# A change to a kernel

A Trainium2 kernel in raw Bass. Each change is traced through the code before it is run; then its result is given, and at the end why.

## The inputs

From the reference program:

~~~python
kernel_name = 'mk_decoder_postln_d1_seqx_r8_77d78c'
~~~

The reference program's inputs, by name, type and shape:

~~~text
x: float32 [64, 128, 128]
ctx_1024: float32 [64, 77, 128]
L0_attn_W_in: float32 [128, 512]
L0_attn_conv_w: float32 [256, 4]
L0_attn_conv_b: float32 [256]
L0_attn_W_x: float32 [256, 96]
L0_attn_W_dt: float32 [64, 256]
L0_attn_b_dt: float32 [256]
L0_attn_A_log: float32 [256, 16]
L0_attn_D: float32 [256]
L0_attn_W_out: float32 [256, 128]
L0_xattn_Wq: float32 [128, 128]
L0_xattn_Wk: float32 [128, 128]
L0_xattn_Wv: float32 [128, 128]
L0_xattn_gru_wih: float32 [384, 128]
L0_xattn_gru_whh: float32 [384, 128]
L0_xattn_gru_bih: float32 [384]
L0_xattn_gru_bhh: float32 [384]
L0_xattn_slot_norm_w: float32 [128]
L0_xattn_input_norm_w: float32 [128]
L0_ffn_Wr: float32 [128, 8]
L0_ffn_br: float32 [8]
L0_ffn_W1: float32 [8, 128, 512]
L0_ffn_W2: float32 [8, 512, 128]
~~~

## The kernel

This version passes the check below. Parts that the changes do not touch are left out, as marked.

~~~python
from contextlib import ExitStack
import concourse.bass as bass
from concourse import mybir
ALU = mybir.AluOpType
ACT = mybir.ActivationFunctionType
F32 = mybir.dt.float32
BF16 = mybir.dt.bfloat16
I32 = mybir.dt.int32
AX_X = mybir.AxisListType.X
P = 128
GB = 4
T = GB * P
# ... lines 13 to 19 left out
def after(count_per_group, k, g):
    return g * count_per_group + (k + 1)
def need(eng, sem, value):
    if isinstance(value, int) and value <= 0:
        return
    eng.wait_ge(sem, value)
# ... lines 26 to 28 left out
def places(nc, stage):
    def sb(name, shape, dt=F32):
        return stage.enter_context(nc.sbuf_tensor(name, shape, dt))
    def psum(name, shape, dt=F32):
        return stage.enter_context(nc.psum_tensor(name, shape, dt))
    def sem(name):
        return stage.enter_context(nc.semaphore(name))
    return sb, psum, sem
def build_program(nc, t, out):
# ... lines 38 to 40 left out
    NS = t["L0_attn_A_log"].shape[1]
    R = t["L0_attn_W_dt"].shape[0]
    C = DI // P
    NG = B // GB
    NT = B * L
    assert L == P and D == P and C == 2 and R + 2 * NS == 96 and T == 512 and NG % 2 == 0
    NE = t["L0_ffn_Wr"].shape[1]
    xs = nc.dram_tensor("sorted_x", [NE * NT + SPARE, XROW], F32).ap()
    with ExitStack() as stack:
        ident = stack.enter_context(nc.sbuf_tensor("ident", [P, P], F32))
# ... lines 51 to 60 left out
        with ExitStack() as first_two:
            M = ctx_in.shape[1]
# ... lines 63 to 69 left out
            with ExitStack() as stage:
                mamba_stage(nc, t, *places(nc, stage), x1T, ident, made, NG, NS, C, R)
            with ExitStack() as stage:
                slot_stage(nc, t, *places(nc, stage), x1T, ident, made, xs, pieces, base, base_start, e_index, NG)
        with ExitStack() as stage:
            expert_stage(nc, t, *places(nc, stage), ident, xs, pieces, base, base_start, e_index, out)
def mamba_stage(nc, t, sb, psum, sem, x1T, ident, made, NG, NS, C, R):
# ... lines 77 to 84 stand in the diff
    SLOTS = 4
    M = t["ctx_1024"].shape[1]
    SCALE = float(P) ** -0.5
    whhT, kq_rows, vw_rows, kq_stored, vw_stored = made
    w_in = sb("w_in", [P, 4 * P])
    w_conv = sb("w_conv", [P, KW, C * P])
# ... lines 91 to 94 left out
    a_neg = sb("a_neg", [P, C, NS])
# ... lines 96 to 101 left out
    eps_col = sb("eps_col", [P, 1])
    x_tok = sb("x_tok", [P, GB, P])
    xdbl = sb("xdbl", [XW, T])
    xb = sb("xb", [P, 2, C, T])
    sz = sb("sz", [P, GB, C * P])
    relu = sb("relu", [P, C, T])
# ... lines 108 to 114 stand in the diff
    state = sb("state", [P, RING, C, T])
    hc = sb("hc", [P, RING, C, T])
    conv_row = hc[:, 1].rearrange("p c t -> p (c t)").rearrange("p (f k) -> p f k", k=KW)
    early = hc[:, 2:4].rearrange("p r c t -> p (r c t)")
    wq, wk, wv = (early[:, k * P:(k + 1) * P] for k in range(3))
    wih, whh, wihT = (early[:, 3 * (k + 1) * P:3 * (k + 2) * P] for k in range(3))
# ... lines 121 to 130 left out
    cent = sb("cent", [P, T])
    sq = sb("sq", [P, T])
    lnv = sq
    bc_dram = nc.dram_tensor("bc_rows", [2, 2, NS, T], F32).ap()
    ps_misc = [psum(f"ps_misc{i}", [P, T]) for i in range(2)]
# ... lines 136 to 144 left out
    b_loaded = [sem(f"b_loaded{s}") for s in range(len(POOL_FEEDS))]
    c_loaded = [sem(f"c_loaded{s}") for s in range(SLOTS)]
    misc_full = sem("misc_full")
    tail_full = sem("tail_full")
    act_pre = sem("act_pre")
    act_tail = sem("act_tail")
    z_full = sem("z_full")
    z_gated = sem("z_gated")
    yt_full = sem("yt_full")
# ... lines 154 to 159 stand in the diff
    state_ready = sem("state_ready")
    hc_ready = sem("hc_ready")
    y_added = sem("y_added")
    yz_ready = sem("yz_ready")
    x1_ready = sem("x1_ready")
    sp_passed = sem("sp_passed")
    pool_done = sem("pool_done")
    s_loaded = sem("s_loaded")
    s_made = sem("s_made")
    s_copied = sem("s_copied")
    ctx_loaded = sem("rows_loaded")
    u_full = sem("unit_full")
# ... lines 172 to 189 stand in the diff
    def apre(name, g):
        return after(len(ACT_PRE), ACT_PRE.index(name), g)
    def atail(name, g):
        return after(len(ACT_TAIL), ACT_TAIL.index(name), g)
    def ppre(name, g):
        return after(len(POOL_PRE), POOL_PRE.index(name), g)
    def unit(name, g):
        return after(len(UNITS), UNITS.index(name), g)
    def fed_count(feeds, g, n):
        return g * len(feeds) + len([m for m in feeds if m <= n])
    def c_value(g, n):
        return (g * 2 + n // 2 // SLOTS + 1) * 16
    def op_bank(g, n, c):
# ... lines 203 to 208 stand in the diff
    def over_c(ap):
        return ap.rearrange("p (o t) -> p o t", o=1).broadcast_to([P, C, T])
    def x_slot(g):
        return x1T[:, bass.ds(g * T, T)]
    block = nc.Block()
    blk = block.__enter__()
    @blk.sync
    def _(sp):
        sp.dma_start(x_tok[:], xv[:, 0]).then_inc(x_loaded, 16)
        for dst, src in [
            (w_in[:], t["L0_attn_W_in"]),
            (conv_row.rearrange("p c k -> p (c k)"), t["L0_attn_conv_w"].rearrange("(o c) k -> o (c k)", o=1).broadcast_to([P, C * P * KW])),
# ... lines 221 to 224 left out
            (a_neg[:], t["L0_attn_A_log"].rearrange("(c p) n -> p c n", p=P)),
# ... lines 226 to 237 left out
        def load_ctx(g):
            need(sp, u_full, unit("P", g - 1))
            sp.dma_start(ctx[:], t["ctx_1024"][g * GB:(g + 1) * GB].rearrange("b m d -> m b d")).then_inc(ctx_loaded, 16)
        def store_kq(g):
            sp.wait_ge(u_read, unit("K", g))
            sp.dma_start(kq_rows[g], kq_out[:]).then_inc(kq_stored, 16)
        def store_vw(g):
            sp.wait_ge(u_read, unit("V1", g))
            sp.dma_start(vw_rows[g, 0:2 * P].rearrange("(k p) f -> p k f", p=P), vw_out[:, 0:2]).then_inc(vw_stored, 16)
            sp.wait_ge(u_read, unit("V2", g))
            sp.dma_start(vw_rows[g, 2 * P:GB * M], vw_out[0:UNIT_ROWS[2], 2]).then_inc(vw_stored, 16)
        load_ctx(0)
        def store_rows(g, par):
            sp.wait_ge(act_pre, apre("dbl", g))
# ... lines 252 to 266 left out
        sp.wait_ge(misc_full, misc("xT", 0))
# ... lines 268 to 272 left out
        def group(g, par, first, last):
            if g + 2 < NG:
                sp.wait_ge(misc_full, misc("xT", g + 1))
# ... lines 276 to 295 left out
    def _(pool):
        pool.memset(ident[:], 0.0).then_inc(consts_pool, 1)
# ... lines 298 to 302 left out
        def prepare(g, par, name):
            if name == "dt":
                pool.wait_ge(act_pre, apre("ln", g))
                pool.tensor_tensor(dt[:, par], relu[:], softp[:], ALU.add).then_inc(pool_pre, 1)
            if name == "dtx":
                need(pool, pool_pre, ppre("dt", g))
                pool.wait_ge(act_pre, apre("xb1", g))
                pool.tensor_tensor(dtx[:, par], dt[:, par], xb[:, par], ALU.mult).then_inc(pool_pre, 1)
            if name == "first":
                pool.wait_ge(pool_pre, ppre("dtx", g))
                pool.sem_inc(pool_done, 1)
                pool.memset(dt[:, par].rearrange("p c (b l) -> p (c b) l", l=P)[:, :, 0:1], HUGE).then_inc(pool_pre, 1)
        def feed(g, par, n):
            s = POOL_FEEDS.index(n)
            pool.wait_ge(b_loaded[s], g * 16 + 16)
            if s == 0:
                pool.wait_ge(pool_pre, ppre("dtx", g))
            need(pool, state_ready, after(U, n * C + C - 1, g) - RING * C)
            pool.tensor_tensor(inp[:, n % RING], dtx[:, par], over_c(b_rows[:, s]), ALU.mult).then_inc(pool_fed, 1)
# ... lines 322 to 324 left out
        def group(g, par, first, last):
            for n in range(NS):
                slot = n // 2 % SLOTS
                pool.wait_ge(state_ready, after(U, n * C + C - 1, g))
                need(pool, y_added, after(NS, n, g) - RING)
                pool.wait_ge(c_loaded[slot], c_value(g, n))
                if first and n == 1:
                    pool.wait_ge(w_scaled, KW)
                if first and n == 2:
                    pool.wait_ge(s_made, 4)
                pool.tensor_tensor(hc[:, n % RING], state[:, n % RING], over_c(c_rows[:, slot, n % 2]), ALU.mult).then_inc(hc_ready, 1)
# ... lines 336 to 344 left out
    def _(act):
        act.wait_ge(w_loaded, 16 * NW)
        act.preload_act_table_set("natural_log_exp_and_others")
        act.activation(a_neg[:], a_neg[:], ACT.Exp).then_inc(a_ready, 1)
        act.wait_ge(a_ready, 1)
        act.mul(a_neg[:], a_neg[:], -1.0).then_inc(a_ready, 1)
        act.wait_ge(a_ready, 2)
        act.wait_ge(consts_pool, 4)
        act.wait_ge(w_scaled, KW)
        def prepare(g, par, name):
            c = int(name[-1]) if name[-1] in "01" else 0
            if name == "xT":
                act.wait_ge(misc_full, misc("xT", g))
                act.copy(x_slot(g), ps_misc[BANK["xT"]][:]).then_inc(act_pre, 1)
            if name in ("xb0", "xb1"):
                if c == 0:
                    need(act, y_added, after(NS, 0, g - 2))
                    need(act, pool_pre, ppre("dtx", g - 2))
                act.wait_ge(misc_full, misc(name, g))
                act.activation(xb[:, par, c], ps_misc[BANK[name]][:], ACT.Silu, bias=conv_b[:, c:c + 1]).then_inc(act_pre, 1)
            if name == "dbl":
                act.wait_ge(misc_full, misc("dbl", g))
                need(act, bc_stored, 16 * g)
                act.copy(xdbl[:], ps_misc[BANK["dbl"]][0:XW]).then_inc(act_pre, 1)
            if name == "BT":
                act.wait_ge(misc_full, misc("BT", g))
                need(act, dve_fed, fed_count(DVE_FEEDS, g - 1, -1))
                act.copy(b_tok[:, par], ps_misc[BANK["BT"]][:, 0:GB * XW].rearrange("p (b w) -> p b w", w=XW)[:, :, R:R + NS]).then_inc(act_pre, 1)
            if name in ("relu0", "relu1"):
                act.wait_ge(misc_full, misc(f"dt{c}", g))
                need(act, pool_pre, ppre("dt", g - 1))
                act.activation(relu[:, c], ps_misc[BANK[f"dt{c}"]][:], ACT.Relu, bias=b_dt[:, c:c + 1]).then_inc(act_pre, 1)
            if name in ("abs0", "abs1"):
                act.activation(softp[:, c], ps_misc[BANK[f"dt{c}"]][:], ACT.Abs, bias=b_dt[:, c:c + 1]).then_inc(act_pre, 1)
            if name == "exp":
                act.wait_ge(act_pre, apre("abs1", g))
                act.activation(softp[:], softp[:], ACT.Exp, scale=-1.0).then_inc(act_pre, 1)
# ... lines 382 to 387 stand in the diff
                act.wait_ge(z_full, after(2, k, g))
                act.activation(sz[:, 2 * k:2 * k + 2].rearrange("p b f -> p (b f)"), ps_misc[BANK[f"z{k}"]][:], ACT.Silu).then_inc(z_gated, 1)
        def turned(g, c):
            act.wait_ge(yt_full, after(C, c, g))
            if c == 0:
                need(act, tail_full, after(2, 0, g - 1))
            act.copy(yzT[:, c], ps_misc[BANK[f"y{c}"]][:]).then_inc(yt_read, 1)
        def centred(g):
            act.wait_ge(tail_full, after(2, 0, g))
            need(act, x1_ready, g)
            act.copy(cent[:], ps_misc[BANK["out"]][:]).then_inc(act_tail, 1)
            act.activation(sq[:], ps_misc[BANK["out"]][:], ACT.Square).then_inc(act_tail, 1)
        def log_variance(g):
            act.wait_ge(tail_full, after(2, 1, g))
# ... lines 402 to 408 stand in the diff
            if name == "P":
                act.copy(ctxT[:], bank[:, 0:GB * M]).then_inc(u_read, 1)
            elif name == "K":
                need(act, kq_stored, 16 * g)
                act.activation(kq_out[:], bank[:, 0:GB * M], ACT.Copy, scale=w_slot[:, 0:1]).then_inc(u_read, 1)
            else:
                k = int(name[1])
                need(act, vw_stored, 32 * g)
                act.copy(vw_out[0:UNIT_ROWS[k], k], bank[0:UNIT_ROWS[k], 0:3 * P]).then_inc(u_read, 1)
# ... lines 418 to 425 stand in the diff
        prepare(0, 0, "xb1")
        act.preload_act_table_set("natural_log_exp_and_others")
        for name in ("dbl", "BT", "relu0", "abs0", "relu1", "abs1", "exp", "ln"):
            prepare(0, 0, name)
        act.wait_ge(s_loaded, 16 * 7)
        act.mul(w_slot[:], w_slot[:], SCALE).then_inc(s_copied, 1)
        act.wait_ge(s_made, 1)
        act.copy(wihT, ps_y[:, 0:2].rearrange("p b c d -> p (b c d)")[:, 0:3 * P]).then_inc(s_copied, 1)
        act.wait_ge(s_made, 2)
        act.copy(whhT[:], ps_y[:, 2:4].rearrange("p b c d -> p (b c d)")[:, 0:3 * P]).then_inc(s_copied, 1)
        act.wait_ge(s_made, 3)
        act.activation(kq_w[:], ps_op[2][:, 0:P], ACT.Copy, scale=w_input[:, 0:1]).then_inc(s_copied, 1)
        act.wait_ge(s_made, 4)
        act.activation(vw_w[:], ps_op[1][:, 0:3 * P], ACT.Copy, scale=w_input[:, 0:1]).then_inc(s_copied, 1)
# ... lines 440 to 452 stand in the diff
                        prepare(g + 1, 1 - par, "xb0")
# ... lines 454 to 473 stand in the diff
        centred(NG - 1)
        log_variance(NG - 1)
        root(NG - 1)
    @blk.vector
    def _(dve):
        dve.wait_ge(w_loaded, 16 * NW)
        dve.wait_ge(consts_pool, 4)
        for k in range(KW):
            dve.tensor_tensor(w_conv[:, k], w_in[:, 0:C * P], conv_row[:, :, k], ALU.mult).then_inc(w_scaled, 1)
        dve.tensor_scalar_add(centre[:], ident[:], -1.0 / P).then_inc(w_scaled, 1)
        for c in range(C):
            dve.tensor_scalar(d_diag[:, c], ident[:], d_col[:, c:c + 1], None, ALU.mult).then_inc(w_scaled, 1)
        dve.wait_ge(w_scaled, KW + 3)
        dve.tensor_reduce(w_mean[:], w_out[:], AX_X, ALU.add).then_inc(w_scaled, 1)
        dve.wait_ge(w_scaled, KW + 4)
        dve.tensor_scalar_mul(w_mean[:], w_mean[:], 1.0 / P).then_inc(w_scaled, 1)
        dve.wait_ge(w_scaled, KW + 5)
        for c in range(C):
            dve.tensor_scalar(w_out[:, c], w_out[:, c], w_mean[:, c:c + 1], None, ALU.subtract).then_inc(w_scaled, 1)
        def gated(g):
            dve.wait_ge(y_added, after(NS, NS - 1, g))
            need(dve, tail_full, after(2, 0, g - 1))
            dve.wait_ge(z_gated, after(2, 1, g))
            dve.tensor_tensor(yz[:].rearrange("p b c d -> p (b c d)"), ps_y[:].rearrange("p b c d -> p (b c d)"),
# ... lines 498 to 504 stand in the diff
            dve.wait_ge(b_spread, fed_count(DVE_FEEDS, g, n))
            need(dve, state_ready, after(U, n * C + C - 1, g) - RING * C)
            dve.tensor_tensor(inp[:, n % RING], dtx[:, par], over_c(ps_b[:]), ALU.mult).then_inc(dve_fed, 1)
# ... lines 508 to 519 stand in the diff
                if n + 1 in DVE_FEEDS:
                    feed(g, par, n + 1)
                elif n == NS - 1 and not last:
                    feed(g + 1, 1 - par, 0)
                scan(g, par, n, 0)
                scan(g, par, n, 1)
                if not first and n == 3:
                    gated(g - 1)
                if not first and n == 12:
                    normed(g - 1)
        over_groups(group)
        gated(NG - 1)
        normed(NG - 1)
    @blk.tensor
# ... lines 534 to 545 stand in the diff
                c = int(name[2])
# ... lines 547 to 555 stand in the diff
                for c in range(C):
                    ins = pe.matmul(bank[0:XW], w_x[:, c], xb[:, par, c], start=c == 0, stop=c == C - 1)
            if name == "BT":
                pe.wait_ge(act_pre, apre("dbl", g))
                for b in range(GB):
                    ins = pe.transpose(bank[:, b * XW:(b + 1) * XW], xdbl[:, b * P:(b + 1) * P], ident[0:XW, 0:XW])
            if name in ("dt0", "dt1"):
                c = int(name[2])
# ... lines 564 to 573 stand in the diff
                pe.wait_ge(act_pre, apre(f"xb{k}", g + 1))
# ... lines 575 to 589 stand in the diff
            else:
                pe.wait_ge(yt_read, after(C, 0, g))
            for b in range(GB):
                ins = pe.transpose(ps_misc[BANK[f"y{c}"]][:, b * P:(b + 1) * P], yz[:, b, c], ident[:])
# ... lines 594 to 610 stand in the diff
            bank = ps_misc[BANK[name]]
            if name == "P":
                pe.wait_ge(ctx_loaded, 16 * g + 16)
                if last:
                    pe.wait_ge(z_gated, after(2, 1, g))
                else:
                    pe.wait_ge(act_pre, apre("abs1", g + 1))
                for b in range(GB):
# ... lines 619 to 625 stand in the diff
                pe.wait_ge(u_read, unit(UNITS[UNITS.index(name) - 1], g))
                ins = pe.matmul(bank[0:UNIT_ROWS[k], 0:3 * P], ctxT[:, k * P:k * P + UNIT_ROWS[k]], vw_w[:], start=True, stop=True)
            ins.then_inc(u_full, 1)
        def start_y(g, par):
            need(pe, yz_ready, g)
            for b in range(GB):
                for c in range(C):
                    pe.matmul(ps_y[:, b, c], xb[:, par, c, b * P:(b + 1) * P], d_diag[:, c], start=b % 2 == 0 and c == 0, stop=False, skip_group_check=True)
        def add_y(g, par, n):
            pe.wait_ge(hc_ready, after(NS, n, g))
            for b in range(GB):
                for c in range(C):
                    ins = pe.matmul(ps_y[:, b, c], hc[:, n % RING, c, b * P:(b + 1) * P], ident[:], start=False, stop=n == NS - 1,
                                    is_transpose=True, skip_group_check=True)
            ins.then_inc(y_added, 1)
        def spread_b(g, par, n):
            if n == 0:
                pe.wait_ge(act_pre, apre("BT", g))
            need(pe, dve_fed, fed_count(DVE_FEEDS, g, n) - 1)
# ... lines 645 to 654 stand in the diff
        for j, w in enumerate((wih, whh)):
            for k in range(3):
                ins = pe.transpose(ps_y[:, 2 * j:2 * j + 2].rearrange("p b c d -> p (b c) d")[:, k], w[:, k * P:(k + 1) * P], ident[:])
            ins.then_inc(s_made, 1)
        pe.matmul(ps_op[2][:, 0:P], wk, wq, start=True, stop=True).then_inc(s_made, 1)
# ... lines 660 to 704 stand in the diff
ITERS = 3
def slot_stage(nc, t, sb, psum, sem, x1T, ident, made, xs, pieces, base, base_start, e_index, NG):
    M = t["ctx_1024"].shape[1]
    NQ = NG // 2
    SCALE = float(P) ** -0.5
    RING = 8
# ... lines 711 to 720 left out
    place_of = {unit: n for n, unit in enumerate(units)}
# ... lines 722 to 744 left out
    sq = [sb(f"sq{k}", [P, T]) for k in range(2)]
# ... lines 746 to 755 left out
    at = [sb(f"at{k}", [M, T]) for k in range(2)]
# ... lines 757 to 778 left out
    which = [sb(f"which{k}", [P, GB]) for k in range(FOUR)]
# ... lines 780 to 827 left out
    u_read = sem("u_read")
# ... lines 829 to 950 left out
    def _(pool):
# ... lines 952 to 979 left out
        def root(n):
            pool.wait_ge(meaned, n + 1)
            pool.tensor_tensor(rs[n % 2][:], ms[n % 2][:], m_half[:], ALU.pow).then_inc(rooted, 1)
        def halve(n):
            wait_h(pool, n)
            need(pool, state_made, ev(STATE, "keep", n - 2))
            pool.tensor_scalar(half[n % 2][:], h_in(n), 0.5, None, ALU.mult).then_inc(halved, 1)
        def residual(g):
            hold(pool, state_made, ev(STATE, "h", place_of[g, ITERS - 1]), passed2[1])
            need(pool, u_full, g - 1)
            pool.tensor_tensor(res2[g % 2][:], h[g % RING][:], x1T[:, g * T:(g + 1) * T], ALU.add).then_inc(summed, 1)
        def over_e(ap):
            return ap.rearrange("p (b o) -> p b o", o=1).broadcast_to([P, GB, NE])
        def logits(g):
# ... lines 994 to 999 left out
            pool.tensor_tensor(lg[k][:], tok[k][:, :, P:], over_e(rstd2[k][:]), ALU.mult).then_inc(logits_made, 1)
            hold(pool, logits_made, ev(LOGITS, "scaled", g), passed2[1])
            pool.tensor_tensor(lg[k][:], lg[k][:], b_r[:].rearrange("p (o e) -> p o e", o=1).broadcast_to([P, GB, NE]), ALU.add).then_inc(logits_made, 1)
# ... lines 1003 to 1012 left out
        def labels(g):
            k = g % 2
            hold(pool, choice_made, ev(CHOICE, "top", g), passed2[1])
            pool.tensor_scalar(row[k][:, :, P], top[g % FOUR][:], 0.5, 0.5, ALU.mult, ALU.add).then_inc(labels_made, 1)
# ... lines 1017 to 1019 left out
        def last_labels(g):
            k, r = g % 2, kept_row(g)
            hold(pool, choice_made, ev(CHOICE, "top", g), passed2[1])
            pool.tensor_scalar(row[r][:, :, P], top[g % FOUR][:], 0.5, 0.5, ALU.mult, ALU.add).then_inc(last_rows[k], 1)
# ... lines 1024 to 1070 left out
    def _(act):
        def sum_ctx(g, batches):
# ... lines 1073 to 1075 left out
            for b in batches:
                act.activation(ctx_sq[:, k, b], ctx[:, k, b], ACT.Square, scale=SCALE, accum_out=ctx_ss[:, k, b:b + 1]).then_inc(ctx_sumsq[k], 1)
        def square(n):
            wait_h(act, n)
            need(act, ssq_full, n - 1)
            act.activation(sq[n % 2][:], h_in(n), ACT.Square).then_inc(squared, 1)
        def copy_scores(n):
            act.wait_ge(scores_full, n + 1)
            act.copy(sc[n % 2][:], ps_s[0:M]).then_inc(scored, 1)
        def exps(n):
# ... lines 1086 to 1088 left out
            for b in range(GB):
                act.activation(ex[p][0:M, b * P:(b + 1) * P], sc[p][:, b * P:(b + 1) * P], ACT.Exp,
                               bias=nmx[p][:, b:b + 1], scale=ctx_r[:, g % RING, b:b + 1], accum_out=se[p][:, b:b + 1]).then_inc(exped, 1)
        def gate_hn(n):
            act.wait_ge(hn_full, n + 1)
            need(act, reset_done, n)
            act.activation(hnb[:], ps_hn[:], ACT.Identity, bias=bias[:, 2:3], scale=0.5).then_inc(hn_read, 1)
        def gate_r(n):
            act.wait_ge(r_full, n + 1)
            act.activation(tr[:], ps_r[:], ACT.Tanh, bias=bias[:, 0:1], scale=0.5).then_inc(r_read, 1)
        def gate_z(n):
            act.wait_ge(z_full, n + 1)
            need(act, state_made, ev(STATE, "mix", n - 1))
            act.activation(tz[:], ps_z[:], ACT.Tanh, bias=bias[:, 1:2], scale=0.5).then_inc(z_read, 1)
# ... lines 1103 to 1105 left out
        def read_u(g, part):
            act.wait_ge(u_full, g + 1)
            need(act, rows_done, g - FOUR + 1)
            bank = ps_u if part == 0 else ps_rs
            act.copy(tok[g % FOUR][:, 2 * part:2 * part + 2].rearrange("p b d -> p (b d)"), bank[:, 0:2 * (P + NE)]).then_inc(u_read, 1)
        def route_tanh(g):
# ... lines 1112 to 1115 left out
            act.activation(route[g % FOUR][:], lg[g % FOUR][:], ACT.Tanh, scale=0.5).then_inc(routed, 1)
# ... lines 1117 to 1151 left out
    def _(dve):
# ... lines 1153 to 1155 left out
        def maxima(n):
# ... lines 1157 to 1160 left out
            dve.tensor_tensor(sc[p][:], sc[p][:], ps_rs[0:M], ALU.mult).then_inc(maxima_made, 1)
# ... lines 1162 to 1166 left out
            dve.scalar_tensor_tensor(nmx[p][:], mx[p][:], -1.0, ctx_r[:, g % RING], ALU.mult, ALU.mult).then_inc(maxima_made, 1)
        def normaliser(n):
# ... lines 1169 to 1173 left out
            dve.tensor_tensor(rser[p][:], rse[p][0:M], ctx_r[:, g % RING], ALU.mult).then_inc(inverse_made, 1)
# ... lines 1175 to 1185 left out
        def reset(n):
            dve.wait_ge(hn_read, n + 1)
            dve.wait_ge(r_read, n + 1)
            dve.scalar_tensor_tensor(rh[:], tr[:], 1.0, hnb[:], ALU.add, ALU.mult).then_inc(reset_done, 1)
        def new_in(n):
            dve.wait_ge(reset_done, n + 1)
            dve.wait_ge(xn_full, n + 1)
            dve.tensor_tensor(pre[:], rh[:], ps_xn[:], ALU.add).then_inc(pre_done, 1)
        def kept(n):
            dve.wait_ge(z_read, n + 1)
            dve.wait_ge(halved, n + 1)
            dve.scalar_tensor_tensor(keep[:], tz[:], 1.0, half[n % 2][:], ALU.add, ALU.mult).then_inc(state_made, 1)
        def mixed(n):
            dve.wait_ge(new_read, n + 1)
            dve.scalar_tensor_tensor(mix[:], tz[:], 1.0, nn[:], ALU.subtract, ALU.mult).then_inc(state_made, 1)
        def new_h(n):
# ... lines 1202 to 1205 left out
            dve.scalar_tensor_tensor(h[g % RING][:], mix[:], -0.5, keep[:], ALU.mult, ALU.add).then_inc(state_made, 1)
        def end_residual(g):
            dve.wait_ge(u_full, g - 1)
            dve.wait_ge(state_made, ev(STATE, "h", place_of[g, ITERS - 1]))
            dve.tensor_tensor(res2[g % 2][:], h[g % RING][:], x1T[:, g * T:(g + 1) * T], ALU.add).then_inc(end_summed, 1)
        def statistics(g):
            k = g % FOUR
            dve.wait_ge(u_read, 2 * g + 2)
# ... lines 1214 to 1228 left out
        def end_scaled(g):
            k = g % FOUR
            dve.wait_ge(end_rooted, g - END + 1)
            dve.tensor_tensor(lg[k][:], tok[k][:, :, P:], over_e(rstd2[k][:]), ALU.mult).then_inc(end_logits, 1)
            hold(dve, end_logits, ev(END_LOGITS, "scaled", g - END), passed2[0])
            dve.tensor_tensor(lg[k][:], lg[k][:], over_b(b_r[:]), ALU.add).then_inc(end_logits, 1)
# ... lines 1235 to 1244 left out
        def highest(g):
# ... lines 1246 to 1251 left out
            dve.scalar_tensor_tensor(cand[k][:], cand[k][:], float(NE), over_b(e_index[:]), ALU.mult, ALU.add).then_inc(choice_made, 1)
            hold(dve, choice_made, ev(CHOICE, "cand", g), passed2[0])
            dve.tensor_reduce(which[k][:], cand[k][:], AX_X, ALU.min).then_inc(choice_made, 1)
        def chosen_expert(g):
# ... lines 1256 to 1260 left out
            dve.tensor_tensor_scan(upto[k][:].rearrange(flat), carry[:].rearrange(flat), hot[k][:].rearrange(flat), 0.0, ALU.mult, ALU.add).then_inc(choice_made, 1)
        def ranks(g):
# ... lines 1263 to 1266 left out
            dve.tensor_tensor(place[k][:], ranked, base[:].rearrange("p (e o) -> p e o", o=1).broadcast_to([P, NE, GB]), ALU.add).then_inc(ranks_made, 1)
# ... lines 1268 to 1338 left out
    def _(pe):
        made_u = [0]
        made_counts = [0]
        def make_u(g, n):
# ... lines 1343 to 1350 left out
            for b in range(GB):
                at_col = (b % 2) * (P + NE)
                bank = ps_u if b < 2 else ps_rs
# ... lines 1354 to 1460 left out
def expert_stage(nc, t, sb, psum, sem, ident, xs, pieces, base, base_start, e_index, out):
# ... lines 1462 to 1563 left out
    def _(pool):
# ... lines 1565 to 1574 left out
        def root(j, buf, pair):
            pool.wait_ge(veps_done, pair + 1)
            w = width(j)
            pool.tensor_tensor(rstd3[:, buf:buf + w], veps3[:, buf:buf + w], m_half3[:, 0:w], ALU.pow).then_inc(rooted3, 1)
# ... lines 1579 to 1592 left out
    def _(act):
# ... lines 1594 to 1600 left out
        def tile(j, buf, turn, half):
# ... lines 1602 to 1608 left out
            if within(j, 5):
                last, last_turn = earlier(buf, turn, 5)
# ... lines 1611 to 1613 left out
    def _(dve):
# ... lines 1615 to 1670 left out
        def tile(j, buf, turn, half):
# ... lines 1672 to 1675 left out
            if within(j, 3):
                last, last_turn = earlier(buf, turn, 3)
# ... lines 1678 to 1738 left out
~~~

## The check

Each version is built for the chip and then run in the instruction-level simulator with its race detector on. The run must end, and the outputs must be finite and agree with the reference within bounds. A version can fail by a data race, a semaphore race, a deadlock, NaN or inf, wrong values, a read of memory that it has not written, or a refusal by the build. The simulator fills memory that was never written with NaN and refuses most reads of bytes that still belong to an earlier tile.

## Change 1, to the kernel above

~~~diff
--- before.py
+++ after.py
@@ -77,8 +77,12 @@
     KW = t["L0_attn_conv_w"].shape[1]
     XW = R + 2 * NS
     U = NS * C
-    POOL_FEEDS = [1, 6, 9, 13]
-    DVE_FEEDS = [n for n in range(NS) if n not in POOL_FEEDS]
+    SIDE = [3, 6, 7, 11, 14]
+    POOL_FEEDS = [1, 5, 9]
+    DVE_FEEDS = [n for n in range(NS) if n not in POOL_FEEDS and n not in SIDE]
+    DIRECT = [n for n in range(NS) if n not in SIDE]
+    EARLY = {6: 2, 7: 4}
+    SCALED = {0: 3, 2: 6, 3: 7, 7: 11, 12: 14}
     RING = 4
     OPS = 3
     PAIRS = NS // 2
@@ -108,7 +112,10 @@
     softp = sb("softp", [P, C, T])
     dt = sb("dt", [P, 2, C, T])
     dtx = sb("dtx", [P, 2, C, T])
+    dtxT = sb("dtxT", [P, GB, C, P])
     b_tok = sb("b_tok", [P, 2, GB, NS])
+    inpT = sb("inpT", [P, 2, GB, C * P])
+    da_side = sb("da_side", [P, 2, C, T])
     b_rows = sb("b_rows", [P, len(POOL_FEEDS), T])
     c_rows = sb("c_rows", [P, SLOTS, 2, T])
     inp = sb("inp", [P, RING, C, T])
@@ -154,6 +161,9 @@
     yt_read = sem("yt_read")
     pool_pre = sem("pool_pre")
     da_ready = sem("da_ready")
+    side_da = sem("side_da")
+    side_scaled = sem("side_scaled")
+    side_full = sem("side_full")
     b_spread = sem("b_spread")
     dve_fed = sem("dve_fed")
     pool_fed = sem("pool_fed")
@@ -172,18 +182,20 @@
     u_read = sem("unit_read")
     xv = t["x"].rearrange("(g b) l d -> l g b d", b=GB)
     NW = 9
-    MISC_PRE = ["xT", "xb0", "xb1", "dbl", "BT", "dt0", "dt1"]
+    MISC_PRE = ["xT", "xb0", "xb1", "dbl", "BT", "dt0", "dt1", "t0", "t1"]
     UNITS = ["P", "K", "V0", "V1", "V2"]
     UNIT_ROWS = [min(P, GB * M - k * P) for k in range(3)]
-    PE_UNIT = {9: "P", 10: "K", 11: "V0", 12: "V1", 13: "V2"}
-    ACT_UNIT = {10: "P", 11: "K", 12: "V0", 13: "V1", 14: "V2"}
     BANK = {"P": 1, "K": 0, "V0": 0, "V1": 0, "V2": 0, "xT": 1, "z0": 0, "z1": 1, "xb0": 0, "xb1": 1, "dbl": 1, "BT": 1,
-            "y0": 0, "y1": 0, "dt0": 0, "dt1": 1, "out": 0, "var": 1}
-    ACT_PRE = ["xT", "xb0", "xb1", "dbl", "BT", "relu0", "abs0", "relu1", "abs1", "exp", "ln"]
+            "y0": 0, "y1": 0, "dt0": 0, "dt1": 1, "t0": 1, "t1": 1, "out": 0, "var": 1}
+    ACT_PRE = ["xT", "xb0", "xb1", "dbl", "BT", "relu0", "abs0", "relu1", "abs1", "exp", "ln", "t0", "t1"]
     ACT_TAIL = ["cent", "sq", "lnv", "rstd"]
     POOL_PRE = ["dt", "dtx", "first"]
-    PE_SLOT = {0: ["xb0"], 1: ["xb1"], 5: ["dbl"], 6: ["BT"], 7: ["dt0", "dt1"]}
-    ACT_SLOT = {0: ["xT"], 5: ["dbl"], 6: ["BT"], 8: ["relu0", "abs0", "relu1", "abs1"], 9: ["exp", "ln"]}
+    PE_SLOT = {0: ["xb0", "xb0+"], 1: ["xb1"], 2: ["xb1+"], 5: ["z0", "z1"], 6: ["dbl"], 7: ["BT", "dt0", "dt1"], 9: ["y0", "P", "y1"],
+               10: ["out"], 11: ["K"], 12: ["var", "V0"], 13: ["V1", "t0"], 14: ["V2", "t1"], 15: ["xT"]}
+    ACT_MID = {0: ["xT"], 6: ["dbl"], 7: ["BT"], 9: ["y0"], 10: ["y1", "P"], 12: ["K"], 13: ["lnv"], 14: ["V1"], 15: ["V2"]}
+    ACT_END = {8: ["relu0", "abs0", "relu1", "abs1"], 9: ["exp", "ln"], 11: ["cent"], 13: ["rstd", "V0"], 14: ["t0"], 15: ["t1"]}
+    Y_ADDS = {n: [n - 2] for n in range(NS)}
+    Y_ADDS.update({2: [], 3: [], 4: [0], 5: [1, 2], 6: [3, 4], 7: [5]})
     POOL_SLOT = {10: ["dt"], 11: ["dtx", "first"]}
     def misc(name, g):
         return after(len(MISC_PRE), MISC_PRE.index(name), g)
@@ -203,6 +215,8 @@
         return ps_op[(g * U + n * C + c) % OPS]
     def op_free(g, n, c):
         return g * U + n * C + c - OPS + 1
+    def side_at(g, n):
+        return g * len(SIDE) + SIDE.index(n)
     def over_groups(group):
         for g in range(NG):
             group(g, g % 2, g == 0, g == NG - 1)
@@ -382,6 +396,9 @@
             if name == "ln":
                 act.wait_ge(act_pre, apre("exp", g))
                 act.activation(softp[:], softp[:], ACT.Ln, bias=1.0).then_inc(act_pre, 1)
+            if name in ("t0", "t1"):
+                act.wait_ge(misc_full, misc(name, g))
+                act.copy(dtxT[:, :, c], ps_misc[BANK[name]][:].rearrange("p (b d) -> p b d", d=P)).then_inc(act_pre, 1)
         def gates(g):
             need(act, yz_ready, g)
             for k in range(2):
@@ -402,7 +419,7 @@
             act.activation(lnv[:], ps_misc[BANK["var"]][:], ACT.Ln, bias=eps_col[:, 0:1], scale=1.0 / P).then_inc(act_tail, 1)
         def root(g):
             act.wait_ge(act_tail, atail("lnv", g))
-            act.activation(ps_misc[BANK["var"]][:], lnv[:], ACT.Exp, scale=-0.5).then_inc(act_tail, 1)
+            act.activation(lnv[:], lnv[:], ACT.Exp, scale=-0.5).then_inc(act_tail, 1)
         def read_unit(g, name):
             act.wait_ge(u_full, unit(name, g))
             bank = ps_misc[BANK[name]]
@@ -418,8 +435,22 @@
         def decay(g, par, n, c):
             if n == 0 and c == 0:
                 act.wait_ge(pool_pre, ppre("first", g))
-            need(act, state_ready, op_free(g, n, c))
-            act.activation(op_bank(g, n, c)[:], dt[:, par, c], ACT.Exp, scale=a_neg[:, c, n:n + 1]).then_inc(da_ready, 1)
+            if n in SIDE:
+                at = side_at(g, n)
+                if at >= 2:
+                    old_g, old = divmod(at - 2, len(SIDE))
+                    act.wait_ge(state_ready, after(U, SIDE[old] * C + c, old_g))
+                act.activation(da_side[:, at % 2, c], dt[:, par, c], ACT.Exp, scale=a_neg[:, c, n:n + 1]).then_inc(side_da, 1)
+            else:
+                need(act, state_ready, op_free(g, n, c))
+                act.activation(op_bank(g, n, c)[:], dt[:, par, c], ACT.Exp, scale=a_neg[:, c, n:n + 1]).then_inc(da_ready, 1)
+        def scaled(g, par, n):
+            at = side_at(g, n)
+            act.wait_ge(act_pre, apre("t1", g))
+            need(act, side_full, (at - 1) * C)
+            for b in range(GB):
+                ins = act.activation(inpT[:, at % 2, b], dtxT[:, b].rearrange("p c d -> p (c d)"), ACT.Copy, scale=b_tok[:, par, b, n:n + 1])
+            ins.then_inc(side_scaled, 1)
         prepare(0, 0, "xT")
         act.preload_act_table_set("silu_and_others")
         prepare(0, 0, "xb0")
@@ -440,13 +471,36 @@
         act.wait_ge(s_copied, 5)
         decay(0, 0, 0, 0)
         decay(0, 0, 0, 1)
+        prepare(0, 0, "t0")
+        prepare(0, 0, "t1")
+        def item(g, par, first, last, name):
+            if name in ACT_PRE:
+                if not last:
+                    prepare(g + 1, 1 - par, name)
+            elif name in UNITS:
+                read_unit(g, name)
+            elif not first:
+                if name in ("y0", "y1"):
+                    turned(g - 1, int(name[1]))
+                if name == "cent":
+                    centred(g - 1)
+                if name == "lnv":
+                    log_variance(g - 1)
+                if name == "rstd":
+                    root(g - 1)
         def group(g, par, first, last):
             for n in range(NS):
                 for c in range(C):
-                    if n < NS - 1:
+                    if n == NS - 1 and not last:
+                        decay(g + 1, 1 - par, 0, c)
+                    elif n + 1 not in EARLY and n < NS - 1:
                         decay(g, par, n + 1, c)
-                    elif not last:
-                        decay(g + 1, 1 - par, 0, c)
+                    if c == 0:
+                        for name in ACT_MID.get(n, []):
+                            item(g, par, first, last, name)
+                if n in EARLY.values():
+                    for c in range(C):
+                        decay(g, par, [m for m in EARLY if EARLY[m] == n][0], c)
                 if n == 4:
                     act.preload_act_table_set("silu_and_others")
                     if not last:
@@ -454,20 +508,10 @@
                         prepare(g + 1, 1 - par, "xb1")
                     gates(g)
                     act.preload_act_table_set("natural_log_exp_and_others")
-                if not first and n == 5:
-                    turned(g - 1, 0)
-                if not first and n == 6:
-                    turned(g - 1, 1)
-                if not last:
-                    for name in ACT_SLOT.get(n, []):
-                        prepare(g + 1, 1 - par, name)
-                if not first and n == 10:
-                    centred(g - 1)
-                if n in ACT_UNIT:
-                    read_unit(g, ACT_UNIT[n])
-                if not first and n == 11:
-                    log_variance(g - 1)
-                    root(g - 1)
+                if n in SCALED:
+                    scaled(g, par, SCALED[n])
+                for name in ACT_END.get(n, []):
+                    item(g, par, first, last, name)
         over_groups(group)
         turned(NG - 1, 0)
         turned(NG - 1, 1)
@@ -498,7 +542,7 @@
                               sz[:].rearrange("p b f -> p (b f)"), ALU.mult).then_inc(yz_ready, 1)
         def normed(g):
             dve.wait_ge(act_tail, atail("rstd", g))
-            dve.tensor_tensor(x_slot(g), cent[:], ps_misc[BANK["var"]][:], ALU.mult).then_inc(x1_ready, 1)
+            dve.tensor_tensor(x_slot(g), cent[:], lnv[:], ALU.mult).then_inc(x1_ready, 1)
         def feed(g, par, n):
             if n == 0:
                 dve.wait_ge(pool_pre, ppre("dtx", g))
@@ -508,12 +552,19 @@
         def scan(g, par, n, c):
             if c == 0:
                 need(dve, hc_ready, after(NS, n, g) - RING)
-            dve.wait_ge(da_ready, after(U, n * C + c, g))
-            if c == 0 and n in POOL_FEEDS:
-                dve.wait_ge(pool_fed, fed_count(POOL_FEEDS, g, n))
-            if c == 0 and n in DVE_FEEDS:
-                dve.wait_ge(dve_fed, fed_count(DVE_FEEDS, g, n))
-            dve.tensor_tensor_scan(state[:, n % RING, c], op_bank(g, n, c)[:], inp[:, n % RING, c], 0.0, ALU.mult, ALU.add).then_inc(state_ready, 1)
+            if n in SIDE:
+                at = side_at(g, n)
+                dve.wait_ge(side_da, at * C + c + 1)
+                dve.wait_ge(side_full, at * C + c + 1)
+                decays, inputs = da_side[:, at % 2, c], op_bank(g, n, c)[:]
+            else:
+                dve.wait_ge(da_ready, after(len(DIRECT) * C, DIRECT.index(n) * C + c, g))
+                if c == 0 and n in POOL_FEEDS:
+                    dve.wait_ge(pool_fed, fed_count(POOL_FEEDS, g, n))
+                if c == 0 and n in DVE_FEEDS:
+                    dve.wait_ge(dve_fed, fed_count(DVE_FEEDS, g, n))
+                decays, inputs = op_bank(g, n, c)[:], inp[:, n % RING, c]
+            dve.tensor_tensor_scan(state[:, n % RING, c], decays, inputs, 0.0, ALU.mult, ALU.add).then_inc(state_ready, 1)
         feed(0, 0, 0)
         def group(g, par, first, last):
             for n in range(NS):
@@ -534,12 +585,11 @@
     def _(pe):
         pe.wait_ge(consts_pool, 4)
         def fill_misc(g, par, name):
-            bank = ps_misc[BANK[name]]
+            bank = ps_misc[BANK[name[0:3]]]
             blocks = bank[:].rearrange("p (b l) -> p b l", l=P)
             if name == "xT":
                 pe.wait_ge(x_loaded, 16 * g + 16)
-                need(pe, act_pre, apre("abs1", g - 1))
-                need(pe, x1_ready, g - 2)
+                need(pe, act_pre, apre("t1", g - 1))
                 for b in range(GB):
                     ins = pe.transpose(bank[:, b * P:(b + 1) * P], x_tok[:, b], ident[:])
             if name in ("xb0", "xb1"):
@@ -547,9 +597,15 @@
                 pe.wait_ge(act_pre, apre("xT", g))
                 if c == 0:
                     need(pe, u_read, unit("V2", g - 2))
-                for s in range(KW):
+                for s in range(KW // 2):
+                    pe.matmul(blocks[:, :, s:], w_conv[:, KW - 1 - s, c * P:(c + 1) * P],
+                              x_slot(g).rearrange("p (b l) -> p b l", l=P)[:, :, 0:P - s], start=s == 0, stop=False)
+                return
+            if name in ("xb0+", "xb1+"):
+                c = int(name[2])
+                for s in range(KW // 2, KW):
                     ins = pe.matmul(blocks[:, :, s:], w_conv[:, KW - 1 - s, c * P:(c + 1) * P],
-                                    x_slot(g).rearrange("p (b l) -> p b l", l=P)[:, :, 0:P - s], start=s == 0, stop=s == KW - 1)
+                                    x_slot(g).rearrange("p (b l) -> p b l", l=P)[:, :, 0:P - s], start=False, stop=s == KW - 1)
             if name == "dbl":
                 pe.wait_ge(act_pre, apre("xb1", g))
                 need(pe, z_gated, after(2, 1, g - 1))
@@ -564,10 +620,20 @@
                 if c == 0:
                     pe.wait_ge(act_pre, apre("dbl", g))
                     need(pe, z_gated, after(2, 0, g - 1))
-                    need(pe, yt_read, after(C, 1, g - 2))
                 else:
                     pe.wait_ge(act_pre, apre("BT", g))
                 ins = pe.matmul(bank[:], w_dt[:, c * P:(c + 1) * P], xdbl[0:R], start=True, stop=True)
+            if name in ("t0", "t1"):
+                c = int(name[1])
+                if c == 0:
+                    pe.wait_ge(pool_pre, ppre("dtx", g))
+                    need(pe, u_read, unit("P", g - 1))
+                    if g > 1:
+                        pe.wait_ge(act_tail, atail("lnv", g - 2))
+                else:
+                    pe.wait_ge(act_pre, apre("t0", g))
+                for b in range(GB):
+                    ins = pe.transpose(bank[:, b * P:(b + 1) * P], dtx[:, par, c, b * P:(b + 1) * P], ident[:])
             ins.then_inc(misc_full, 1)
         def fill_z(g, k, last):
             if not last:
@@ -575,15 +641,17 @@
             elif k == 0:
                 pe.wait_ge(u_read, unit("V2", g - 1))
             else:
-                pe.wait_ge(x1_ready, g - 1)
+                pe.wait_ge(act_pre, apre("t1", g))
             for b in range(2):
                 at = (g * GB + 2 * k + b) * P
                 ins = pe.matmul(ps_misc[BANK[f"z{k}"]][:, b * C * P:(b + 1) * C * P], x1T[:, at:at + P], w_in[:, C * P:], start=True, stop=True)
             ins.then_inc(z_full, 1)
-        def turn_y(g, c, last):
+        def turn_y(g, c):
             if c == 0:
                 pe.wait_ge(yz_ready, g + 1)
-                if g < NG - 1:
+                if g + 2 < NG:
+                    pe.wait_ge(act_pre, apre("abs0", g + 2))
+                elif g + 1 < NG:
                     pe.wait_ge(z_gated, after(2, 0, g + 1))
                 else:
                     pe.wait_ge(u_read, unit("V2", g))
@@ -594,17 +662,13 @@
             ins.then_inc(yt_full, 1)
         def project(g):
             pe.wait_ge(yt_read, after(C, 1, g))
-            if g + 2 < NG:
-                pe.wait_ge(act_pre, apre("abs0", g + 2))
             bank = ps_misc[BANK["out"]]
             for c in range(C):
                 pe.matmul(bank[:], w_out[:, c], yzT[:, c], start=c == 0, stop=False)
             pe.matmul(bank[:], centre[:], x_slot(g), start=False, stop=True).then_inc(tail_full, 1)
         def variance(g):
             pe.wait_ge(act_tail, atail("sq", g))
-            if g == NG - 1:
-                pe.wait_ge(x1_ready, g)
-            else:
+            if g < NG - 1:
                 pe.wait_ge(u_read, unit("P", g + 1))
             pe.matmul(ps_misc[BANK["var"]][:], all_one[:], sq[:], start=True, stop=True).then_inc(tail_full, 1)
         def fill_unit(g, name, last):
@@ -619,7 +683,10 @@
                     ins = pe.transpose(bank[:, b * M:(b + 1) * M], ctx[:, b], ident[0:M, 0:M])
             elif name == "K":
                 pe.wait_ge(u_read, unit("P", g))
-                need(pe, act_tail, atail("sq", g - 1))
+                if g > 0:
+                    pe.wait_ge(act_tail, atail("sq", g - 1))
+                else:
+                    pe.wait_ge(act_pre, apre("abs0", 1))
                 ins = pe.matmul(bank[:, 0:GB * M], kq_w[:], ctxT[:], start=True, stop=True)
             else:
                 k = int(name[1])
@@ -645,10 +712,17 @@
             for b in range(GB):
                 ins = pe.transpose(ps_b[:, b * P:(b + 1) * P], b_tok[:, par, b, n:n + 1].broadcast_to([P, P]), ident[:])
             ins.then_inc(b_spread, 1)
+        def side_input(g, n, c):
+            at = side_at(g, n)
+            pe.wait_ge(side_scaled, at + 1)
+            pe.wait_ge(state_ready, op_free(g, n, c))
+            for b in range(GB):
+                ins = pe.transpose(op_bank(g, n, c)[:, b * P:(b + 1) * P], inpT[:, at % 2, b, c * P:(c + 1) * P], ident[:])
+            ins.then_inc(side_full, 1)
         fill_misc(0, 0, "xT")
         pe.wait_ge(w_loaded, 16 * NW)
         pe.wait_ge(w_scaled, KW)
-        for name in ("xb0", "xb1", "dbl", "BT", "dt0", "dt1"):
+        for name in ("xb0", "xb0+", "xb1", "xb1+", "dbl", "BT", "dt0", "dt1"):
             fill_misc(0, 0, name)
         pe.wait_ge(w_scaled, KW + 7)
         pe.wait_ge(s_loaded, 16 * 7)
@@ -660,45 +734,53 @@
         pe.wait_ge(s_copied, 2)
         pe.matmul(ps_op[1][:, 0:3 * P], wv, wihT, start=True, stop=True).then_inc(s_made, 1)
         spread_b(0, 0, 0)
+        pe.wait_ge(act_pre, apre("abs1", 0))
+        fill_misc(0, 0, "t0")
+        fill_misc(0, 0, "t1")
         fill_misc(1, 1, "xT")
         pe.wait_ge(s_copied, 5)
         def group(g, par, first, last):
             for n in range(NS):
+                if n + 1 in SIDE:
+                    side_input(g, n + 1, 0)
                 if n + 2 in DVE_FEEDS:
                     spread_b(g, par, n + 2)
                 elif n + 2 == NS and not last:
                     spread_b(g + 1, 1 - par, 0)
-                if n == 4:
-                    fill_z(g, 0, last)
-                    fill_z(g, 1, last)
-                if n < 2 and not first:
-                    add_y(g - 1, 1 - par, NS - 2 + n)
-                if n == 4:
-                    start_y(g, par)
-                    add_y(g, par, 0)
-                    add_y(g, par, 1)
-                if n == 5:
-                    add_y(g, par, 2)
-                if n >= 5:
-                    add_y(g, par, n - 2)
-                if not first and n in (5, 6):
-                    turn_y(g - 1, n - 5, last)
-                if not last:
-                    for name in PE_SLOT.get(n, []):
+                if n + 1 in SIDE:
+                    side_input(g, n + 1, 1)
+                for k in Y_ADDS[n]:
+                    if k < 0:
+                        if not first:
+                            add_y(g - 1, 1 - par, NS + k)
+                        continue
+                    if k == 0:
+                        start_y(g, par)
+                    add_y(g, par, k)
+                for name in PE_SLOT.get(n, []):
+                    if name in UNITS:
+                        fill_unit(g, name, last)
+                    elif name in ("z0", "z1"):
+                        fill_z(g, int(name[1]), last)
+                    elif name == "xT":
+                        if g + 2 < NG:
+                            fill_misc(g + 2, par, name)
+                    elif name in ("y0", "y1"):
+                        if not first:
+                            turn_y(g - 1, int(name[1]))
+                    elif name == "out":
+                        if not first:
+                            project(g - 1)
+                    elif name == "var":
+                        if not first:
+                            variance(g - 1)
+                    elif not last:
                         fill_misc(g + 1, 1 - par, name)
-                if not first and n == 9:
-                    project(g - 1)
-                if not first and n == 10:
-                    variance(g - 1)
-                if n in PE_UNIT:
-                    fill_unit(g, PE_UNIT[n], last)
-                if n == NS - 1 and g + 2 < NG:
-                    fill_misc(g + 2, par, "xT")
         over_groups(group)
         add_y(NG - 1, 1, NS - 2)
         add_y(NG - 1, 1, NS - 1)
-        turn_y(NG - 1, 0, True)
-        turn_y(NG - 1, 1, True)
+        turn_y(NG - 1, 0)
+        turn_y(NG - 1, 1)
         project(NG - 1)
         variance(NG - 1)
     block.__exit__(None, None, None)
~~~

### Trace

1. Hunks in order.
   - SIDE, POOL_FEEDS, DVE_FEEDS, DIRECT, EARLY and SCALED split the 16 states. PE_SLOT and ACT_END end at index 15, as the old `n == NS - 1` xT slot does, so NS = 16.
   - New SBUF: `dtxT`, `inpT`, `da_side`. New semaphores: side_da, side_scaled, side_full.
   - MISC_PRE and ACT_PRE gain t0 and t1. Slot tables and Y_ADDS are rewritten, and `side_at` is added.
   - ScalarE: t0/t1 copies, `root` into `lnv`, side decays, `scaled`, new slot order.
   - VectorE: `normed` reads lnv, and `scan` has two forms.
   - TensorE: xb split in halves, t0/t1, moved waits on banks 0 and 1, `side_input`, new group order.

2. Space and operands. Added bytes per partition: dtxT 4*2*128*4 = 4096, inpT 8192, da_side 8192, less 2048 from b_rows, so 18432. The total cannot be formed, since declarations are left out. No PSUM is added. A side scan reads decays from SBUF and inputs from one PSUM bank; the Trainium skill's PSUM page allows VectorE one PSUM tensor input. `scale=b_tok[:, par, b, n:n+1]` is a [P,1] pointer, the form that K uses with `w_slot[:, 0:1]`.

3. Is the side input the right value? t0 transposes `dtx[:, par, c, b*P..]`, so the bank holds [l, b, d], copied to `dtxT[:, :, c]`. `scaled` multiplies row l by B[l, b, n]. `side_input` transposes back to [d, l] in column block b. That is dtx*B, as `feed` gives. Before each first read, dtxT is written by t0/t1 (`act.wait_ge(act_pre, apre("t1", g))`) and inpT by `scaled`; lnv is written by `root` before `normed` reads it.

4. Counts. Side decays on ScalarE: 3 at n=2, then 6 at the end of n=2, 7 at the end of n=4, 11 at n=10, 14 at n=13. That is `side_at` order 0,1,2,3,4, c inner, so `at * C + c + 1` is exact. DIRECT is emitted in order too: n=5 and n=6 skip 6 and 7, and n=15 emits state 0 of the next group. TensorE makes 3,6,7,11,14 at n=2,5,6,10,13, matching side_full.

5. Can a slot of da_side or inpT be overwritten early? at=2 (n=7) waits for state_ready after(U, 3*2+c, 0), the scan of at=0. In group 1, at=5 gives divmod(3,5) = (0,3), the scan of state 11. `scaled` at=2 needs side_full 2, so both transposes of at=0 are done; at=5 needs 8. `scaled` increments only on its fourth ACTIVATE; the Trainium skill calls ScalarE's queue strict FIFO, so the last one covers the others.

6. Op banks. `side_input(g,n,c)` waits for `op_free`, so the scan three indices back has left the bank, and `decay` skips SIDE. For state 3, c=0, index 6: state_ready 4, so scan (1,1) has finished. A direct decay three indices later waits for the side scan itself. No two engines meet in one bank.

7. Does the scan/TensorE order deadlock? At n=5, side_input(6,1) needs scan (5,0): decay 5 is issued at ScalarE n=4 before `gates`, and Pool feed 5 needs only scan 1. `gates` then waits for z0, issued in TensorE n=5 after y adds 1 and 2. At n=6, side(7,1) needs scan (6,0), whose decay was made at n=2. At n=13, side(14,1) needs scan (13,0), which follows `normed` at VectorE n=12, which waits for rstd at ScalarE's end of n=13. That needs var from TensorE n=12, and ScalarE up to there waits only for scan (12,0), through decay(13,1). It closes without a cycle.

8. B spreads: DVE_FEEDS is 0,2,4,8,10,12,13,15. The spread of 13 at n=11 needs feed 12, issued by VectorE at n=11. Spread 15 at n=13 needs feed 13, from VectorE n=12. Spread of the next 0 at n=14 needs feed 15, before scan 14. All are reachable.

9. y adds: n=4 [0], 5 [1,2], 6 [3,4], 7 [5], 8 [6] … 15 [13], then 14 and 15 at the next n=0 and 1, or the tail. Each appears once and in order. Pool's hc 4 needs y add 0, at n=4, after `gated` at VectorE n=3. The hc ring makes no cycle.

10. Bank 0 in order: xb0, z0, dt0, y0, y1, out, K, V0, V1, V2. xb0 waits for V2's read, z0 for xb0, dt0 for z_gated. y0 waits for abs0 of g+2 in turn_y's numbering, replacing the wait removed from `project`. y1 waits for y0's read, out for y1's, K for sq or, at g=0, abs0 of group 1. In the last group y0 waits for z_gated, and the tail y0 for V2.

11. Bank 1: xT, xb1, z1, dbl, BT, dt1, P, var, t0, t1, xT. P waits for abs1, var for u_read P. t0 waits for u_read P and lnv (none at g=1, where no var exists yet), t1 for t0, xT for t1. The last z1 waits for t1 of its own group. Removed `x1_ready` waits: were they needed? They guarded rstd in the var bank; it now sits in lnv. The next writer of that buffer, `centred`, has `need(act, x1_ready, g)`. The removed wait in `variance(NG-1)` is covered too: sq(NG-1) follows lnv(NG-2) on ScalarE.

12. Split xb: the first half leaves its group open with no increment; xb1's rest comes at n=2. In between TensorE touches ps_op, ps_b and ps_y only, never bank 1. The skill clears bits per bank, so the accumulation survives. misc_full order still follows MISC_PRE.

13. dtxT reuse: t0 of g+1 is copied at the end of n=14 behind its wait on misc_full, and TensorE makes that t0 only after `side_input` for state 14 has waited for side_scaled of the last `scaled`, at n=12. dtx reuse: Pool's next write of that half waits for act_pre xb1, which follows the t1 copy on ScalarE. Prologue: TensorE waits for abs1 before t0(0); Pool's dtx(0) needs only ln and xb1, issued earlier.

14. The sync loads of b_rows and Pool's feed positions are left out; printed code indexes them by POOL_FEEDS. No printed line contradicts three entries.

15. Weighing: no fault found. The riskiest new access is TensorE writing op_bank beside ScalarE decays and VectorE scans, closed by `pe.wait_ge(state_ready, op_free(g, n, c))`. The remaining risk lies in unprinted feed lines and the space total. The forecast is a pass.

Verdict before the run: it passes the check (chance of passing: 80 in 100).

### Result

The version passed the check.

## Why change 1 passed

A near version failed with a data race:

~~~text
RaceCondition: Single-core race (core 0)
READ(da_side) without proper synchronization with prior op WRITE(da_side) which is Activation instruction #34, but this READ is only synchronized with Activation instructions through #33.
Prior Instruction I-2188 : ACT Activation out=[dt.float32@da_side_set+512:[[2048, 128], [1, 512]]] in=[dt.float32@dt_set+512:[[2048, 128], [1, 512]], 0, dt.float32@a_neg_set+19:[[32, 128], [1, 1]], 0] func=ActivationFunctionType.Exp  update:S[side_da]++1
[cut]
~~~

From that version to this one:

~~~diff
--- before.py
+++ after.py
@@ -82,6 +82,5 @@
     DVE_FEEDS = [n for n in range(NS) if n not in POOL_FEEDS and n not in SIDE]
     DIRECT = [n for n in range(NS) if n not in SIDE]
-    DECAYS = {n: [n + 1] for n in range(NS)}
-    DECAYS.update({2: [3, 6], 4: [5, 7], 5: [], 6: []})
+    EARLY = {6: 2, 7: 4}
     SCALED = {0: 3, 2: 6, 3: 7, 7: 11, 12: 14}
     RING = 4
@@ -493,12 +492,14 @@
             for n in range(NS):
                 for c in range(C):
-                    for m in DECAYS[n]:
-                        if m < NS:
-                            decay(g, par, m, c)
-                        elif not last:
-                            decay(g + 1, 1 - par, 0, c)
+                    if n == NS - 1 and not last:
+                        decay(g + 1, 1 - par, 0, c)
+                    elif n + 1 not in EARLY and n < NS - 1:
+                        decay(g, par, n + 1, c)
                     if c == 0:
                         for name in ACT_MID.get(n, []):
                             item(g, par, first, last, name)
+                if n in EARLY.values():
+                    for c in range(C):
+                        decay(g, par, [m for m in EARLY if EARLY[m] == n][0], c)
                 if n == 4:
                     act.preload_act_table_set("silu_and_others")
~~~

The easiest place to break was the single counter `side_da`, shared by all side decays. `scan` waits for `dve.wait_ge(side_da, at * C + c + 1)`, so ScalarE must issue them in `side_at` order with `c` inner. Two lines keep that order: `elif n + 1 not in EARLY and n < NS - 1:` keeps state 6 out of the `c` loop, where its turn would be n=5, and `for c in range(C):` under `if n in EARLY.values():` issues it after both halves of state 3.

The near version had `DECAYS.update({2: [3, 6], 4: [5, 7], 5: [], 6: []})` with `m` inside the `c` loop. At n=2 it issued (3,0), (6,0), (3,1), (6,1). The scan of state 3, c=1, waits for 2, which (6,0) already supplies.

The message fits: `da_side_set+512` is slot 0, c=1, and `a_neg_set+19` is 1*16+3, so state 3, c=1. That write is #34, and synchronization reached only #33, by this order (6,0). The message does not name the reader; likely it is that scan. The rule, from the code and the message, is that a count on a semaphore shared by one engine's compute instructions, as `side_da` is, names an instruction only through its position in issue order. At n=4 only state 7 is a side state, so that pair kept its order in both versions.

The trace in hindsight. The forecast was right. Step 4 decided it: "6 at the end of n=2" with "c inner" is the order the near version lacked.

Step 7's "waits only for scan (12,0)" is false: up to `rstd`, ScalarE also waits on `u_full` for K, `tail_full` for lnv, and `side_full` (5g+3)*2 in `scaled` for state 14. Those waits also complete, so no cycle follows. The same step's "Pool feed 5 needs only scan 1" is false too: `feed` also waits for `b_loaded[1]`, whose load is among the left-out lines.

Step 12's "ps_op, ps_b and ps_y only" is false: between `xb1` and `xb1+`, `Y_ADDS[2]` is empty, so only `ps_op` (state 3, c=0 and c=1) and `ps_b` (state 4) are written.

Steps 2 and 14 rested on left-out lines; the pass settles the space total, and it settles the Pool feed loads for the check, not for a chip.

To carry over. When decays for several states share one semaphore and some are issued early, list the real issue order across both the state and the half loops and check each wait value against it.
